# A change to a kernel

A Trainium2 kernel in Tile. Each change is traced through the code before it is run; then its result is given, and at the end why.

## The inputs

From the reference program:

~~~python
kernel_name = 'mk_adj_preln_d2_adj_1024_c7a37e'
def setup_inputs(seed: int = 0):
    np.random.seed(seed)
    _w = jnp.asarray
    def _rec_inputs():
        import jax
        import jax.numpy as jnp
        _gk = jax.random.key(seed)
        x = 7.22e-05 + 1 * jax.random.normal(jax.random.fold_in(_gk, 1), (2708, 1024), jnp.float32)
        _w = (1.0 + jnp.arange(2708, dtype=jnp.float32)) ** -0.5
        _w = _w / _w.mean()
        _pij = jnp.clip(0.0118168 * _w[:, None] * _w[None, :], 0.0, 1.0)
        _a = jax.random.uniform(jax.random.fold_in(_gk, 2), (2708, 2708)) < _pij
        adj = _a.astype(jnp.int32)
        return x, adj
    x, adj = _rec_inputs()
    def _L0_gnn_setup():
        import jax, jax.numpy as jnp
        import numpy as np
        N, D, O = (8192, 1024, 1024)
        key = jax.random.key(seed)
        ks = jax.random.split(key, 6)
        s = 1.0 / np.sqrt(D)
        x = jax.random.normal(ks[0], (N, D), dtype=jnp.float32)
        adj = jax.random.randint(ks[1], (N, N), 0, 2, dtype=jnp.int32)
        Wf = jax.random.normal(ks[2], (D, D), dtype=jnp.float32) * s
        Wg = jax.random.normal(ks[3], (D, D), dtype=jnp.float32) * s
        W = jax.random.normal(ks[4], (D, O), dtype=jnp.float32) * s
        bf = jnp.zeros((D,), dtype=jnp.float32)
        bg = jnp.zeros((D,), dtype=jnp.float32)
        bW = jnp.zeros((O,), dtype=jnp.float32)
        return {'x': x, 'adj': adj, 'Wf': Wf, 'bf': bf, 'Wg': Wg, 'bg': bg, 'W': W, 'bW': bW}
    _L0_gnn_all = _L0_gnn_setup()
    _L0_gnn_in = {k: v for k, v in _L0_gnn_all.items() if k in ('Wf', 'bf', 'Wg', 'bg', 'W', 'bW', )}
    del _L0_gnn_all
    def _L1_gnn_setup():
        import jax, jax.numpy as jnp
        import numpy as np
        N = 8192
        F_IN = 1024
        F_OUT = 1024
        ALPHA = 0.2
        NEG_INF = -9000000000000000.0
        key = jax.random.key(seed)
        k0, k1, k2, k3, k4 = jax.random.split(key, 5)
        input = jax.random.normal(k0, (N, F_IN), dtype=jnp.float32)
        W = jax.random.normal(k1, (F_IN, F_OUT), dtype=jnp.float32) * np.sqrt(2.0 / (F_IN + F_OUT)).astype(np.float32)
        a1 = jax.random.normal(k2, (F_OUT, 1), dtype=jnp.float32) * 0.05
        a2 = jax.random.normal(k3, (F_OUT, 1), dtype=jnp.float32) * 0.05
        adj = jax.random.randint(k4, (N, N), 0, 2, dtype=jnp.int32)
        return {'input': input, 'adj': adj, 'W': W, 'a1': a1, 'a2': a2}
    _L1_gnn_all = _L1_gnn_setup()
    _L1_gnn_in = {k: v for k, v in _L1_gnn_all.items() if k in ('W', 'a1', 'a2', )}
    del _L1_gnn_all
    return {
        "x": x,
        "adj": adj,
        "L0_gnn_Wf": _L0_gnn_in["Wf"],
        "L0_gnn_bf": _L0_gnn_in["bf"],
        "L0_gnn_Wg": _L0_gnn_in["Wg"],
        "L0_gnn_bg": _L0_gnn_in["bg"],
        "L0_gnn_W": _L0_gnn_in["W"],
        "L0_gnn_bW": _L0_gnn_in["bW"],
        "L1_gnn_W": _L1_gnn_in["W"],
        "L1_gnn_a1": _L1_gnn_in["a1"],
        "L1_gnn_a2": _L1_gnn_in["a2"],
    }
~~~

## The kernel

This version passes the check below. Lines that stand in the diff are not repeated here, as marked.

~~~python
from contextlib import ExitStack
import concourse.bass as bass
import concourse.tile as tile
from concourse import mybir
from concourse.masks import make_identity
from concourse._compat import with_exitstack
FP = mybir.dt.float32
BF = mybir.dt.bfloat16
I32 = mybir.dt.int32
AF = mybir.ActivationFunctionType
OP = mybir.AluOpType
AX = mybir.AxisListType
BIG = 2.0 ** 100
EPS = 1e-5
# ... lines 15 to 20 stand in the diff
    tc: tile.TileContext,
    x: bass.AP,
    adj: bass.AP,
    wf: bass.AP,
    bf: bass.AP,
    wg: bass.AP,
    bg: bass.AP,
    w0: bass.AP,
    bw: bass.AP,
    w1: bass.AP,
    a1: bass.AP,
    a2: bass.AP,
    out: bass.AP,
):
# ... lines 35 to 60 stand in the diff
    def slot(name, shape=(P, W), dt=FP):
        return slots.tile(list(shape), dt, tag="slot", name=name)
    def bank(name, shape=(P, W), dt=FP):
# ... lines 64 to 73 stand in the diff
    identb = consts.tile([P, P], BF, name="identb")
    nc.vector.tensor_copy(identb, ident)
    eps = consts.tile([P, 1], FP, name="eps")
    nc.vector.memset(eps, EPS)
    ones = consts.tile([P, 1], FP, name="ones")
    nc.vector.memset(ones, 1.0)
    flip = [0]
# ... lines 81 to 93 stand in the diff
        for cl in cols:
            n = cl.shape[0]
# ... lines 96 to 107 stand in the diff
            for k in range(NC):
                ps = bank("wT_ps")
                for i in range(4):
                    nc.tensor.transpose(ps[:, i * P:(i + 1) * P],
# ... lines 112 to 139 stand in the diff
            ps = bank("M_ps")
            for k in range(NC):
                nc.tensor.matmul(ps, wfT[k][a // 4][:, (a % 4) * P:(a % 4 + 1) * P], wgT[k][b],
# ... lines 143 to 148 stand in the diff
            nc.vector.bn_stats(st[:n, i], xt[:n, i * (D // 2):(i + 1) * (D // 2)])
        mv = stats.tile([P, 2], FP, name="mv")
        nc.vector.bn_aggr(mv[:n], st[:n].rearrange("p a b -> p (a b)"))
        rs = stats.tile([P, 1], FP, name="rs")
        nc.scalar.activation(rs[:n], mv[:n, 1:2], AF.Sqrt, bias=eps[:n])
# ... lines 154 to 163 stand in the diff
            ht = row("h")
            if n < P:
# ... lines 166 to 179 stand in the diff
            ps = bank("h_ps")
            o = 0
            for ht, (_, n) in zip(hts, panels[p]):
                nc.tensor.transpose(ps[:, o:o + n], ht[:n, c * P:(c + 1) * P], ident[:n, :n])
# ... lines 184 to 202 stand in the diff
            for s in range(0, N, 2 * W):
                cw = min(2 * W, N - s)
                a = rows_.tile([P, 2 * W], I32, tag="row", name="adj_i")
                nc.sync.dma_start(a[:n, :cw], adj[r0:r0 + n, s:s + cw])
                m = slot("nm", (P, 2 * W), BF)
# ... lines 208 to 240 stand in the diff
        m = stats.tile([P, 4], FP, name="mcol")
        nc.vector.memset(m, 0.0)
        o = 0
        for i, (_, n) in enumerate(panels[p]):
            nc.tensor.transpose(ps[:n, i * P:i * P + P], acc[:, o:o + n], ident)
            nc.vector.tensor_reduce(m[:n, i:i + 1], ps[:n, i * P:i * P + P], AX.X, OP.max)
            o += n
        return m
    def column_sum_inverse(p, acc):
        ps = bank("sum_ps")
        r = stats.tile([P, 4], FP, name="rcol")
        o = 0
        for i, (_, n) in enumerate(panels[p]):
            nc.tensor.matmul(ps[:n, i:i + 1], acc[:, o:o + n], ones, start=True, stop=True)
# ... lines 255 to 397 stand in the diff
    def take_softmax(p):
        got["sm"] = softmax(p, got["S"], got["m"])
    def take_sums(p, sm):
# ... lines 401 to 428 stand in the diff
        w = width[p]
# ... lines 430 to 476 stand in the diff
def kernel(**inputs):
    import numpy as _np
    import concourse.bacc as _bacc
    import concourse.tile as _tile
    from concourse import mybir as _mybir
    from concourse.bass_utils import run_bass_kernel_spmd as _run
    nc = _bacc.Bacc("TRN2", target_bir_lowering=False, num_devices=1)
    arrays, args = {}, []
    for name in _INS:
        a = _np.ascontiguousarray(inputs[name])
        arrays[f"in_{name}_dram"] = a
        args.append(nc.dram_tensor(f"in_{name}_dram", a.shape, _mybir.dt.from_np(a.dtype), kind="ExternalInput").ap())
    for i, (shape, dtype) in enumerate(_OUTS):
        dt = _mybir.dt.from_np(_np.dtype(dtype))
        args.append(nc.dram_tensor(f"out_{i}_dram", shape, dt, kind="ExternalOutput").ap())
    with _tile.TileContext(nc) as tc:
        kernel_body(tc, *args)
    r = _run(nc, [arrays], core_ids=[0])
    got = tuple(r.results[0][f"out_{i}_dram"] for i in range(len(_OUTS)))
    return got[0]
~~~

## The check

Each version is built for the chip and then run in the instruction-level simulator with its race detector on. The run must end, and the outputs must be finite and agree with the reference within bounds. A version can fail by a data race, a semaphore race, a deadlock, NaN or inf, wrong values, a read of memory that it has not written, or a refusal by the build. The simulator fills memory that was never written with NaN and refuses most reads of bytes that still belong to an earlier tile. Tile gives a tile its slot at its first write; tiles of one tag take their slots in the order in which the code first writes them, while other ready work may be reordered; a deadlock over slots is found when the kernel is built. The race detector takes semaphore waits and drains, with what follows from them, as order. Queue order serves between TensorE's matmuls and transposes, except in the row-tile case below; on another engine it does not order a compute instruction's write after an earlier compute instruction's read, whatever the distance. It also counts as data races, when nothing orders them, two engines on one PSUM bank and 32-partition quadrant, reads included; two matmuls from different row tiles of one tiling mode into one bank and quadrant; and two Pool instructions in which different Q7 cores both read or both write the same 16 partitions, the cores being counted from each operand's start partition. A wait on an engine's compute instruction covers its earlier compute instructions. Most reads of SBUF or PSUM bytes last written under another tensor's name are refused, padding included.

## Change 1, to the kernel above

~~~diff
--- before.py
+++ after.py
@@ -15,6 +15,8 @@
 ALPHA = 0.2
 P = 128
 W = 512
+H = W // 2
+M1, M2, M3, M5, M6, M7, M4 = range(7)
 @with_exitstack
 def kernel_body(
     ctx: ExitStack,
@@ -35,26 +37,41 @@
     nc = tc.nc
     N, D = x.shape
     NC = D // P
-    tiles, panels = [], []
-    left = list(range(0, N, W))
-    n_full = (N // (2 * W)) * 2
-    for p in range(n_full):
-        panels.append([(p * W + i * P, P) for i in range(W // P)])
-    rest, at = N - n_full * W, n_full * W
-    halves = [rest - rest // 2, rest // 2] if rest > W else [rest] if rest else []
-    for hw in halves:
-        panels.append([(at + o, min(P, hw - o)) for o in range(0, hw, P)])
-        at += hw
-    for pt in panels:
-        tiles += pt
+    NH = NC // 2
+    NP = -(-N // W)
+    NP += NP % 2
+    left, panels, at = N, [], 0
+    full = (N - 1) // (2 * W) if N % (2 * W) else N // (2 * W)
+    widths = [W] * (2 * full)
+    rest = N - sum(widths)
+    if rest:
+        assert rest % 2 == 0
+        widths += [rest // 2] * 2
+    for w in widths:
+        assert w % 2 == 0
+        panels.append([(at + o, min(P, w - o)) for o in range(0, w, P)])
+        at += w
+    tiles = [t for q in panels for t in q]
     NT, NP = len(tiles), len(panels)
     first = [sum(len(q) for q in panels[:p]) for p in range(NP)]
-    col0 = [pt[0][0] for pt in panels]
-    width = [sum(n for _, n in pt) for pt in panels]
+    width = widths
+    pair_panels = []
+    p = 0
+    while p < NP:
+        if p + 3 < NP and widths[p] == widths[p + 3]:
+            pair_panels += [(p, p + 2), (p + 1, p + 3)]
+            p += 4
+        else:
+            pair_panels.append((p, p + 1))
+            p += 2
+    pairs = [(first[a] + i, first[b] + i) for a, b in pair_panels for i in range(len(panels[a]))]
+    NQ = len(pairs)
+    pair_of = {t: (q, k) for q, ts in enumerate(pairs) for k, t in enumerate(ts)}
+    rows_of = [tiles[a][1] for a, _ in pairs]
     consts = ctx.enter_context(tc.tile_pool(name="consts", bufs=1))
-    slots = ctx.enter_context(tc.tile_pool(name="slots", bufs=74))
+    slots = ctx.enter_context(tc.tile_pool(name="slots", bufs=82))
     strm = ctx.enter_context(tc.tile_pool(name="strm", bufs=3))
-    rows_ = ctx.enter_context(tc.tile_pool(name="rows", bufs=6))
+    rows_ = ctx.enter_context(tc.tile_pool(name="rows", bufs=5))
     stats = ctx.enter_context(tc.tile_pool(name="stats", bufs=4))
     psum = ctx.enter_context(tc.tile_pool(name="psum", bufs=8, space=bass.MemoryType.PSUM))
     dram = ctx.enter_context(tc.tile_pool(name="dram", bufs=1, space=bass.MemoryType.DRAM))
@@ -64,10 +81,11 @@
         return psum.tile(list(shape), dt, tag="bank", name=name)
     def row(name):
         return rows_.tile([P, D], FP, tag="row", name=name)
-    hT_d = [dram.tile([P, NC, P], FP, name=f"hT_d{t}") for t in range(NT)]
-    q_d = [dram.tile([P, NC, W], FP, name=f"q_d{p}") for p in range(NP)]
-    h_d = [dram.tile([P, NC, NT, P], FP, name=f"h{l}_d") for l in range(2)]
-    mk_d = [dram.tile([P, NT, W], BF, name=f"mk_d{p}") for p in range(NP)]
+    hs_d = [dram.tile([P, 7, len(panels[a]), NH, P], FP, name=f"hs_d{i}") for i, (a, _) in enumerate(pair_panels)]
+    q_d = [dram.tile([P, 7, NH, H], FP, name=f"q_d{p}") for p in range(NP)]
+    hg_d = [dram.tile([P, 7, NH, NQ, P], FP, name=f"hg{l}_d") for l in range(2)]
+    h_d = [[dram.tile([P, D], FP, name=f"h{l}_d{t}") for t in range(NT)] for l in range(2)]
+    mk_d = [dram.tile([P, NQ, 2, W], BF, name=f"mk_d{p}") for p in range(NP)]
     x1_d = [dram.tile([P, D], FP, name=f"x1_d{t}") for t in range(NT)]
     ident = consts.tile([P, P], FP, name="ident")
     make_identity(nc, ident)
@@ -81,13 +99,30 @@
     def copy(o, i):
         flip[0] ^= 1
         (nc.vector.tensor_copy if flip[0] else nc.scalar.copy)(o, i)
+    later, credit = [], [0.0]
+    def behind(us):
+        credit[0] = min(credit[0] + us, 2 * us)
+        while later and credit[0] > 0:
+            cost, go = later.pop(0)
+            credit[0] -= cost
+            go()
+    def flush():
+        while later:
+            later.pop(0)[1]()
     def row_to_all(v, name):
         t = row(name)
         nc.sync.dma_start(t, bass.AP(tensor=v.tensor, offset=v.offset, ap=[[0, P], [1, D]]))
         return t
-    def dot(o, a, b):
-        junk = row("junk")
-        nc.vector.scalar_tensor_tensor(junk[:o.shape[0]], a, 1.0, b, op0=OP.mult, op1=OP.mult, accum_out=o)
+    def dot2(o, ws, b):
+        n = o.shape[0]
+        part = stats.tile([P, 2], FP, name="part")
+        for e in range(2):
+            junk = slot("junk")
+            nc.vector.scalar_tensor_tensor(junk[:n], ws[e], 1.0, b[e], op0=OP.mult, op1=OP.mult,
+                                           accum_out=part[:n, e:e + 1])
+        nc.vector.tensor_add(o, part[:n, 0:1], part[:n, 1:2])
+    def halves(t, n=P):
+        return [t[:n, e * W:(e + 1) * W] for e in range(2)]
     def spread(o, cols):
         ps = bank("sp_ps")
         w = 0
@@ -96,12 +131,12 @@
             nc.tensor.transpose(ps[:, w:w + n], cl.to_broadcast([n, P]), ident[:n, :n])
             w += n
         copy(o, ps[:, :w])
+    def sub(o, a, b):
+        nc.vector.tensor_tensor(o, a, b, OP.subtract)
     def load_half(w, c, e, name):
         t = slot(name)
         nc.sync.dma_start(t, w[c * P:(c + 1) * P, e * W:(e + 1) * W])
         return t
-    def load_rows(w, name):
-        return [[load_half(w, c, e, f"{name}{c}_{e}") for e in range(2)] for c in range(NC)]
     def transposed(ws, name):
         res = [[slot(f"{name}T{k}_{a}") for a in range(2)] for k in range(NC)]
         for a in range(2):
@@ -112,28 +147,19 @@
                                         ws[4 * a + i][k // 4][:, (k % 4) * P:(k % 4 + 1) * P], ident)
                 copy(res[k][a], ps)
         return res
+    wf_s = [[load_half(wf, c, e, f"wf{c}_{e}") for e in range(2)] for c in range(NC)]
     bfb, bgb = row_to_all(bf, "bfb"), row_to_all(bg, "bgb")
-    wf_s = load_rows(wf, "wf")
-    wg_s = load_rows(wg, "wg")
-    def dot2(o, ws, b):
-        part = stats.tile([P, 2], FP, name="part")
-        for e in range(2):
-            junk = slot("junk2")
-            nc.vector.scalar_tensor_tensor(junk, ws[e], 1.0, b[:, e * W:(e + 1) * W], op0=OP.mult, op1=OP.mult,
-                                           accum_out=part[:, e:e + 1])
-        nc.vector.tensor_add(o, part[:, 0:1], part[:, 1:2])
+    wg_s = [[load_half(wg, c, e, f"wg{c}_{e}") for e in range(2)] for c in range(NC)]
     u = consts.tile([P, NC], FP, name="u")
     v = consts.tile([P, NC], FP, name="v")
+    c0 = consts.tile([P, 1], FP, name="c0")
     wfT = transposed(wf_s, "wf")
     wgT = transposed(wg_s, "wg")
     for c in range(NC):
-        dot2(u[:, c:c + 1], wg_s[c], bfb)
-        dot2(v[:, c:c + 1], wf_s[c], bgb)
-    c0 = consts.tile([P, 1], FP, name="c0")
-    dot(c0, bfb, bgb)
-    vb = [slot(f"vb{g}") for g in range(2)]
-    for g in range(2):
-        spread(vb[g], [v[:, 4 * g + i:4 * g + i + 1] for i in range(4)])
+        dot2(v[:, c:c + 1], wf_s[c], halves(bgb))
+    for c in range(NC):
+        dot2(u[:, c:c + 1], wg_s[c], halves(bfb))
+    dot2(c0, halves(bfb), halves(bgb))
     M = [[None, None] for _ in range(NC)]
     for a in range(NC):
         for b in range(2):
@@ -143,6 +169,9 @@
                                  start=(k == 0), stop=(k == NC - 1))
             M[a][b] = slot(f"M{a}_{b}")
             copy(M[a][b], ps)
+    vb = [slot(f"vb{g}") for g in range(2)]
+    for g in range(2):
+        spread(vb[g], [v[:, 4 * g + i:4 * g + i + 1] for i in range(4)])
     def normalize(ht, xt, n):
         st = stats.tile([P, 2, 6], FP, name="bn")
         for i in range(2):
@@ -154,10 +183,26 @@
         nc.vector.reciprocal(rs[:n], rs[:n])
         nc.vector.tensor_scalar(ht[:n], xt[:n], mv[:n, 0:1], rs[:n], op0=OP.subtract, op1=OP.mult)
         nc.vector.tensor_scalar(ht[:n], ht[:n], 0.0, None, op0=OP.max)
-    def store_h(l, t, ht, n):
-        nc.gpsimd.dma_start(h_d[l][:, :, t, :], ht.rearrange("p (c q) -> p c q", q=P))
-    nr = consts.tile([P, NT], FP, name="nr")
-    for p in range(NP):
+    def left_sums(a11, a12, a21, a22):
+        s = [slot(f"ls{i}") for i in range(4)]
+        s1, s2, s3, s4 = (t[:, :a11.shape[1]] for t in s)
+        nc.vector.tensor_add(s1, a21, a22)
+        sub(s2, s1, a11)
+        sub(s3, a11, a21)
+        sub(s4, a12, s2)
+        return {M1: a11, M2: a12, M3: s4, M4: a22, M5: s1, M6: s2, M7: s3}
+    def pair_h(l, t, hb):
+        q, k = pair_of[t]
+        if not k:
+            nc.gpsimd.dma_start(h_d[l][t], hb)
+            return
+        ha = row("ha")
+        nc.sync.dma_start(ha, h_d[l][pairs[q][0]])
+        ls = left_sums(ha[:, :W], hb[:, :W], ha[:, W:], hb[:, W:])
+        for m, s in ls.items():
+            nc.gpsimd.dma_start(hg_d[l][:, m, :, q, :], s.rearrange("p (c d) -> p c d", d=P))
+    r_ = consts.tile([P, NT], FP, name="r")
+    def transposed_h(p):
         hts = []
         for i, (r0, n) in enumerate(panels[p]):
             t = first[p] + i
@@ -166,14 +211,9 @@
                 nc.vector.memset(ht, 0.0)
             nc.sync.dma_start(ht[:n], x[r0:r0 + n, :])
             normalize(ht, ht, n)
-            store_h(0, t, ht, n)
-            part = stats.tile([P, 2], FP, name="part")
-            for e in range(2):
-                junk = slot("junk2")
-                nc.vector.scalar_tensor_tensor(junk[:n], ht[:n, e * W:(e + 1) * W], 1.0, vb[e][:n], op0=OP.mult,
-                                               op1=OP.mult, accum_out=part[:n, e:e + 1])
-            nc.vector.tensor_add(nr[:n, t:t + 1], part[:n, 0:1], part[:n, 1:2])
-            nc.vector.tensor_scalar(nr[:n, t:t + 1], nr[:n, t:t + 1], c0[:n], -1.0, op0=OP.add, op1=OP.mult)
+            dot2(r_[:n, t:t + 1], halves(ht, n), [vb[e][:n] for e in range(2)])
+            nc.vector.tensor_add(r_[:n, t:t + 1], r_[:n, t:t + 1], c0[:n])
+            pair_h(0, t, ht)
             hts.append(ht)
         hp = []
         for c in range(NC):
@@ -184,19 +224,41 @@
                 o += n
             hp.append(slot(f"hp{c}"))
             copy(hp[c][:, :o], ps[:, :o])
-            o = 0
-            for i, (_, n) in enumerate(panels[p]):
-                nc.gpsimd.dma_start(hT_d[first[p] + i][:, c, :n], hp[c][:, o:o + n])
-                o += n
+        return hp
+    def pair_hT(i, ha, hb):
+        a, w = pair_panels[i][0], width[pair_panels[i][0]]
+        nt, part = w // P, w % P
+        for c in range(NH):
+            ls = left_sums(ha[c][:, :w], ha[c + NH][:, :w], hb[c][:, :w], hb[c + NH][:, :w])
+            for m, s in ls.items():
+                nc.gpsimd.dma_start(hs_d[i][:, m, :nt, c, :], s[:, :nt * P].rearrange("p (t j) -> p t j", j=P))
+                if part:
+                    nc.gpsimd.dma_start(hs_d[i][:, m, nt, c, :part], s[:, nt * P:])
+    def project_q(p, hp):
         w = width[p]
+        h = w // 2
+        qs = []
         for b in range(NC):
             ps = bank("q_ps")
             for k in range(NC):
                 nc.tensor.matmul(ps[:, :w], M[k][b // 4][:, (b % 4) * P:(b % 4 + 1) * P], hp[k][:, :w],
                                  start=(k == 0), stop=(k == NC - 1))
-            qt = slot("q_ev")
-            nc.scalar.activation(qt[:, :w], ps[:, :w], AF.Identity, bias=u[:, b:b + 1])
-            nc.gpsimd.dma_start(q_d[p][:, b, :w], qt[:, :w])
+            qs.append(slot(f"q{b}"))
+            nc.scalar.activation(qs[b][:, :w], ps[:, :w], AF.Identity, bias=u[:, b:b + 1])
+        for c in range(NH):
+            lo, hi = qs[c], qs[c + NH]
+            t12, t34 = slot("t12"), slot("t34")
+            sub(t12[:, :h], lo[:, h:w], lo[:, :h])
+            sub(t12[:, h:w], hi[:, h:w], t12[:, :h])
+            sub(t34[:, :h], hi[:, h:w], lo[:, h:w])
+            sub(t34[:, h:w], hi[:, :h], t12[:, h:w])
+            two = lambda t: t[:, :w].rearrange("p (k i) -> p k i", k=2)
+            nc.gpsimd.dma_start(q_d[p][:, M1, c, :h], lo[:, :h])
+            nc.gpsimd.dma_start(q_d[p][:, M2:M3 + 1, c, :h], two(hi))
+            nc.gpsimd.dma_start(q_d[p][:, M5:M6 + 1, c, :h], two(t12))
+            nc.gpsimd.dma_start(q_d[p][:, M7:M4 + 1, c, :h], two(t34))
+    def transposed_mask(p):
+        w = width[p]
         nm = []
         for r0, n in panels[p]:
             pieces = []
@@ -208,33 +270,23 @@
                 nc.vector.tensor_scalar(m[:n, :cw], a[:n, :cw], 0.0, -BIG, op0=OP.is_le, op1=OP.mult)
                 pieces.append(m)
             nm.append(pieces)
-        for t0 in range(0, NT, 2):
+        for q in range(NQ):
             ps = bank("mk_ps", (P, 2, W), BF)
             mt = slot("mk_ev", (P, 2, W), BF)
-            for k in range(2):
-                j0, nj = tiles[t0 + k]
+            for k, t in enumerate(pairs[q]):
+                j0, nj = tiles[t]
                 s, c = divmod(j0, 2 * W)
                 o = 0
                 for i, (_, n) in enumerate(panels[p]):
                     nc.tensor.transpose(ps[:nj, k, o:o + n], nm[i][s][:n, c:c + nj], identb[:n, :n])
                     o += n
-            if tiles[t0][1] == P and tiles[t0 + 1][1] == P:
-                copy(mt[:, :, :w], ps[:, :, :w])
-                nc.gpsimd.dma_start(mk_d[p][:, t0:t0 + 2, :w], mt[:, :, :w])
-            else:
-                for k in range(2):
-                    nj = tiles[t0 + k][1]
-                    copy(mt[:nj, k, :w], ps[:nj, k, :w])
-                    nc.gpsimd.dma_start(mk_d[p][:nj, t0 + k, :w], mt[:nj, k, :w])
-    def load_mask(p, t0):
+            n = rows_of[q]
+            copy(mt[:n, :, :w], ps[:n, :, :w])
+            nc.gpsimd.dma_start(mk_d[p][:n, q, :, :w], mt[:n, :, :w])
+    def load_mask(p, q):
         mt = slot("mask", (P, 2, W), BF)
-        w = width[p]
-        if tiles[t0][1] == P and tiles[t0 + 1][1] == P:
-            nc.sync.dma_start(mt[:, :, :w], mk_d[p][:, t0:t0 + 2, :w])
-        else:
-            for k in range(2):
-                nj = tiles[t0 + k][1]
-                nc.sync.dma_start(mt[:nj, k, :w], mk_d[p][:nj, t0 + k, :w])
+        w, n = width[p], rows_of[q]
+        nc.sync.dma_start(mt[:n, :, :w], mk_d[p][:n, q, :, :w])
         return mt
     def column_max(p, acc):
         ps = bank("mx_ps")
@@ -255,143 +307,226 @@
             nc.vector.reciprocal(r[:n, i:i + 1], ps[:n, i:i + 1])
             o += n
         return r
-    def add_up(sm, t, Pt, w):
-        n, k = tiles[t][1], t % 2
-        if t in (2, 3):
-            nc.vector.tensor_add(sm[k][:, :w], Pt[t - 2][:, :w], Pt[t][:, :w])
-        elif t > 3:
-            nc.vector.tensor_add(sm[k][:n, :w], sm[k][:n, :w], Pt[t][:n, :w])
-    def aggregate(l, p, Pt, then={}):
-        w, G = width[p], NT // 2
-        gT = []
-        for c in range(NC):
-            ps = bank("g_ps")
-            for t0 in range(0, NT, G):
-                hc = strm.tile([P, G, P], FP, tag="hc", name="hc")
-                nc.sync.dma_start(hc, h_d[l][:, c, t0:t0 + G, :])
-                for t in range(t0, t0 + G):
-                    n = tiles[t][1]
-                    nc.tensor.matmul(ps[:, :w], hc[:n, t - t0, :], Pt[t][:n, :w],
-                                     start=(t == 0), stop=(t == NT - 1))
-            g = slot(f"gT{c}")
-            copy(g[:, :w], ps[:, :w])
-            gT.append(g)
-            if c in then:
-                then[c]()
+    def weights_ready(p, q, S, sm, T1):
+        w, n = width[p], rows_of[q]
+        h = w // 2
+        a, b = (S[t] for t in pairs[q])
+        if q == 0:
+            nc.vector.tensor_copy(sm[0][:, :w], a[:, :w])
+            nc.vector.tensor_copy(sm[1][:, :w], b[:, :w])
+        else:
+            nc.vector.tensor_add(sm[0][:n, :w], sm[0][:n, :w], a[:n, :w])
+            nc.vector.tensor_add(sm[1][:n, :w], sm[1][:n, :w], b[:n, :w])
+        if q == NQ - 1:
+            nc.vector.tensor_add(sm[0][:, :w], sm[0][:, :w], sm[1][:, :w])
+        if q % 2 == 0:
+            T1.append(slot("T1"))
+        sub(T1[q // 2][:n, (q % 2) * H:(q % 2) * H + h], a[:n, h:w], a[:n, :h])
+        sub(a[:n, h:w], b[:n, h:w], a[:n, h:w])
+    def aggregate(l, p, S, T1, then={}):
+        w = width[p]
+        h = w // 2
+        gT = [slot(f"gT{c}") for c in range(NC)]
+        lo, hi = slice(0, h), slice(h, w)
+        def right(m, q):
+            n = rows_of[q]
+            a, b = (S[t] for t in pairs[q])
+            return {M1: a[:n, lo], M2: b[:n, lo], M3: b[:n, hi], M5: T1[q // 2][:n, (q % 2) * H:(q % 2) * H + h],
+                    M6: a[:n, lo], M7: a[:n, hi], M4: b[:n, lo]}[m]
+        def product(m, acc, start, evict):
+            for d in range(NH):
+                hc = strm.tile([P, NQ, P], FP, tag="hc", name="hc")
+                nc.sync.dma_start(hc, hg_d[l][:, m, d])
+                for q in range(NQ):
+                    nc.tensor.matmul(acc[d][:, :h], hc[:rows_of[q], q, :], right(m, q), start=(start and q == 0),
+                                     stop=(q == NQ - 1), skip_group_check=True)
+                evict(d)
+                behind(3.0)
+            if m in then:
+                then[m]()
+        m1 = [slot(f"m1_{i}") for i in range(2)]
+        m15 = [slot(f"m15_{i}") for i in range(2)]
+        u2 = [slot(f"u2_{i}") for i in range(2)]
+        part = lambda t, d: t[d // 2][:, (d % 2) * H:(d % 2) * H + h]
+        X = [bank(f"gx{d}") for d in range(NH)]
+        product(M1, X, True, lambda d: nc.scalar.copy(part(m1, d), X[d][:, :h]))
+        for q in range(NQ):
+            n = rows_of[q]
+            a, b = (S[t] for t in pairs[q])
+            sub(a[:n, lo], b[:n, hi], right(M5, q))
+        Y = [bank(f"gy{d}") for d in range(NH)]
+        product(M5, Y, True, lambda d: nc.vector.tensor_add(part(m15, d), Y[d][:, :h], part(m1, d)))
+        product(M2, X, False, lambda d: nc.scalar.copy(gT[d][:, lo], X[d][:, :h]))
+        for q in range(NQ):
+            n = rows_of[q]
+            a, b = (S[t] for t in pairs[q])
+            sub(b[:n, lo], b[:n, lo], a[:n, lo])
+        Z = [bank(f"gz{d}") for d in range(NH)]
+        product(M6, Z, True, lambda d: nc.vector.tensor_add(part(u2, d), Z[d][:, :h], part(m1, d)))
+        product(M3, Y, False, lambda d: nc.vector.tensor_add(gT[d][:, hi], Y[d][:, :h], part(u2, d)))
+        product(M7, Z, False, lambda d: nc.vector.tensor_add(gT[d + NH][:, hi], Z[d][:, :h], part(m15, d)))
+        product(M4, Z, False, lambda d: nc.vector.tensor_add(gT[d + NH][:, lo], Z[d][:, :h], part(m1, d)))
         return gT
-    def project(p, gT, w_d, name, finish):
-        ws = load_rows(w_d, name)
-        o = 0
-        for i, (_, n) in enumerate(panels[p]):
-            pss = []
-            for e in range(2):
-                ps = bank("o_ps")
-                for c in range(NC):
-                    nc.tensor.matmul(ps[:n], gT[c][:, o:o + n], ws[c][e], start=(c == 0), stop=(c == NC - 1))
-                pss.append(ps)
-            finish(first[p] + i, i, pss)
-            o += n
+    def project(p, gT, w_d, name, finish, by_tile):
+        ws = [None, None]
+        nt = len(panels[p])
+        at = [sum(n for _, n in panels[p][:i]) for i in range(nt)]
+        order = [(i, e) for i in range(nt) for e in range(2)] if by_tile else [(i, e) for e in range(2) for i in range(nt)]
+        for i, e in order:
+            n = panels[p][i][1]
+            if ws[e] is None:
+                ws[e] = [load_half(w_d, c, e, name) for c in range(NC)]
+            ps = bank("o_ps")
+            for c in range(NC):
+                nc.tensor.matmul(ps[:n], gT[c][:, at[i]:at[i] + n], ws[e][c], start=(c == 0), stop=(c == NC - 1))
+            finish(first[p] + i, i, e, ps)
+            behind(4.0)
     bwb = [slot(f"bwb{e}") for e in range(2)]
     wab = [[slot(f"wab{k}_{e}") for e in range(2)] for k in range(2)]
-    for e in range(2):
-        nc.sync.dma_start(bwb[e], bass.AP(tensor=bw.tensor, offset=bw.offset + e * W, ap=[[0, P], [1, W]]))
     wa = consts.tile([P, 2, NC], FP, name="wa")
+    f = [consts.tile([P, NT], FP, name=f"f{k}") for k in range(2)]
+    f2s = consts.tile([P, NT], FP, name="f2s")
+    for k in range(2):
+        nc.vector.memset(f[k], 0.0)
     def prepare_layer1():
+        for e in range(2):
+            nc.sync.dma_start(bwb[e], bass.AP(tensor=bw.tensor, offset=bw.offset + e * W, ap=[[0, P], [1, W]]))
         ab = [row_to_all(a, f"ab{k}") for k, a in enumerate((a1, a2))]
         for c in range(NC):
             ws = [load_half(w1, c, e, "w1a") for e in range(2)]
             for k in range(2):
-                dot2(wa[:, k, c:c + 1], ws, ab[k])
+                dot2(wa[:, k, c:c + 1], ws, halves(ab[k]))
+    def prepare_layer1_too():
         for k in range(2):
             for e in range(2):
                 spread(wab[k][e], [wa[:, k, 4 * e + i:4 * e + i + 1] for i in range(4)])
-    f = [consts.tile([P, NT], FP, name=f"f{k}") for k in range(2)]
-    for k in range(2):
-        nc.vector.memset(f[k], 0.0)
-    f2s = consts.tile([P, NT], FP, name="f2s")
     def scores(p):
         w = width[p]
-        q = []
-        for b in range(NC):
-            qt = slot(f"q{b}")
-            nc.sync.dma_start(qt[:, :w], q_d[p][:, b, :w])
-            q.append(qt)
-        nrb = slot("nrb")
-        spread(nrb[:, :w], [nr[:n, first[p] + i:first[p] + i + 1] for i, (_, n) in enumerate(panels[p])])
-        acc = slot("acc")
-        S = []
-        for t in range(NT):
-            n = tiles[t][1]
-            if t % 2 == 0:
-                mk = load_mask(p, t)
-            hT = strm.tile([P, NC, P], FP, tag="hT", name="hT")
-            nc.sync.dma_start(hT[:, :, :n], hT_d[t][:, :, :n])
-            ps = bank("s_ps")
-            for k in range(NC):
-                nc.tensor.matmul(ps[:n, :w], hT[:, k, :n], q[k][:, :w], start=(k == 0), stop=(k == NC - 1))
-            s = slot(f"S{t}")
-            nc.vector.tensor_tensor(s[:n, :w], ps[:n, :w], nrb[:n, :w], OP.max)
-            nc.vector.tensor_tensor(s[:n, :w], s[:n, :w], mk[:n, t % 2, :w], OP.add)
-            S.append(s)
-            if t == 1:
-                nc.vector.tensor_tensor(acc[:, :w], S[0][:, :w], S[1][:, :w], OP.max)
-            elif t > 1:
-                nc.vector.tensor_tensor(acc[:n, :w], acc[:n, :w], s[:n, :w], OP.max)
-        return S, acc
+        h = w // 2
+        lo, hi = slice(0, h), slice(h, w)
+        B = [[slot(f"qb{m}_{g}", (P, 2, H)) for g in range(NH // 2)] for m in range(7)]
+        for m in (M1, M6, M5, M7, M2, M4, M3):
+            for g in range(NH // 2):
+                nc.sync.dma_start(B[m][g][:, :, :h], q_d[p][:, m, 2 * g:2 * g + 2, :h])
+        rb = slot("rb")
+        spread(rb[:, :w], [r_[:n, first[p] + i:first[p] + i + 1] for i, (_, n) in enumerate(panels[p])])
+        acc = [slot(f"acc{k}") for k in range(2)]
+        S = [None] * NT
+        for q in range(NQ):
+            n = rows_of[q]
+            i, j = next((i, pairs[q][0] - first[a]) for i, (a, _) in enumerate(pair_panels)
+                        if first[a] <= pairs[q][0] < first[a] + len(panels[a]))
+            mk = load_mask(p, q)
+            sa, sb = slot("Sa"), slot("Sb")
+            S[pairs[q][0]], S[pairs[q][1]] = sa, sb
+            def product(m, ps, start):
+                A = slot("As", (P, NH, P))
+                nc.sync.dma_start(A[:, :, :n], hs_d[i][:, m, j, :, :n])
+                for k in range(NH):
+                    nc.tensor.matmul(ps[:n, :h], A[:, k, :n], B[m][k // 2][:, k % 2, :h], start=(start and k == 0),
+                                     stop=(k == NH - 1), skip_group_check=True)
+            X, Y, Z = (bank(f"s{k}") for k in "xyz")
+            m1, t = slot("sm1"), slot("st")
+            product(M1, X, True)
+            for s in (lo, hi):
+                nc.vector.tensor_add(m1[:n, s], X[:n, :h], rb[:n, s])
+            product(M6, Z, True)
+            nc.vector.tensor_add(t[:n, lo], Z[:n, :h], m1[:n, hi])
+            product(M5, Y, True)
+            nc.vector.tensor_add(t[:n, hi], Y[:n, :h], m1[:n, hi])
+            product(M7, Z, False)
+            nc.vector.tensor_add(sb[:n, hi], Z[:n, :h], t[:n, hi])
+            product(M2, X, False)
+            nc.vector.tensor_add(sa[:n, lo], X[:n, :h], rb[:n, lo])
+            product(M4, Z, False)
+            nc.vector.tensor_add(sb[:n, lo], Z[:n, :h], m1[:n, lo])
+            product(M3, Y, False)
+            nc.vector.tensor_add(sa[:n, hi], Y[:n, :h], t[:n, lo])
+            for k, s in enumerate((sa, sb)):
+                nc.vector.scalar_tensor_tensor(s[:n, :w], s[:n, :w], 0.0, mk[:n, k, :w], op0=OP.max, op1=OP.add)
+            for k, s in enumerate((sa, sb)):
+                if q == 0:
+                    nc.vector.tensor_copy(acc[k][:, :w], s[:, :w])
+                else:
+                    nc.vector.tensor_tensor(acc[k][:n, :w], acc[k][:n, :w], s[:n, :w], OP.max)
+            behind(4.0)
+        nc.vector.tensor_tensor(acc[0][:, :w], acc[0][:, :w], acc[1][:, :w], OP.max)
+        return S, acc[0]
     def softmax(p, S, m):
         w = width[p]
         mb = slot("mb")
         spread(mb[:, :w], [m[:n, i:i + 1] for i, (_, n) in enumerate(panels[p])])
-        sm = [slot(f"sm{k}") for k in range(2)]
-        for t in range(NT):
-            n = tiles[t][1]
-            nc.vector.tensor_tensor(S[t][:n, :w], S[t][:n, :w], mb[:n, :w], OP.subtract)
-            nc.scalar.activation(S[t][:n, :w], S[t][:n, :w], AF.Exp)
-            if t >= 2:
-                add_up(sm, t - 2, S, w)
-        for t in (NT - 2, NT - 1):
-            add_up(sm, t, S, w)
-        nc.vector.tensor_add(sm[0][:, :w], sm[0][:, :w], sm[1][:, :w])
-        return sm[0]
+        sm, T1 = [slot(f"sm{k}") for k in range(2)], []
+        def exps(q):
+            n = rows_of[q]
+            for t in pairs[q]:
+                sub(S[t][:n, :w], S[t][:n, :w], mb[:n, :w])
+                nc.scalar.activation(S[t][:n, :w], S[t][:n, :w], AF.Exp)
+        def step(q):
+            def go():
+                if q < NQ:
+                    exps(q)
+                if q:
+                    weights_ready(p, q - 1, S, sm, T1)
+            return go
+        for q in range(NQ + 1):
+            later.append((3.5, step(q)))
+        return sm[0], T1
     mx = [None] * NP
-    def running_max(t0):
-        for p in range(NP):
-            mk = load_mask(p, t0)
-            w = width[p]
-            for t in (t0, t0 + 1):
-                n = tiles[t][1]
-                if t == 0:
-                    mx[p] = slot(f"mx{p}")
-                    nc.vector.tensor_scalar(mx[p][:, :w], mk[:, 0, :w], f[1][:, 0:1], None, op0=OP.add)
-                else:
-                    nc.vector.scalar_tensor_tensor(mx[p][:n, :w], mk[:n, t % 2, :w], f[1][:n, t:t + 1], mx[p][:n, :w],
-                                                   op0=OP.add, op1=OP.max)
+    def running_max(q):
+        def step(p):
+            def go():
+                mk = load_mask(p, q)
+                w, n = width[p], rows_of[q]
+                for k, t in enumerate(pairs[q]):
+                    if q == 0 and k == 0:
+                        mx[p] = slot(f"mx{p}")
+                        nc.vector.tensor_scalar(mx[p][:, :w], mk[:, 0, :w], f[1][:, t:t + 1], None, op0=OP.add)
+                    else:
+                        nc.vector.scalar_tensor_tensor(mx[p][:n, :w], mk[:n, k, :w], f[1][:n, t:t + 1], mx[p][:n, :w],
+                                                       op0=OP.add, op1=OP.max)
+            return go
+        return [(1.3, step(p)) for p in range(NP)]
     def finish0(r):
-        def go(t, i, pss):
+        xs = {}
+        def go(t, i, e, ps):
             r0, n = tiles[t]
-            xt = row("x_res")
-            nc.sync.dma_start(xt[:n], x[r0:r0 + n, :])
-            for e in range(2):
-                xe = xt[:n, e * W:(e + 1) * W]
-                nc.gpsimd.tensor_add(xe, xe, bwb[e][:n])
-                nc.vector.scalar_tensor_tensor(xe, pss[e][:n], r[:n, i:i + 1], xe, op0=OP.mult, op1=OP.add)
+            if t not in xs:
+                xs[t] = row("x_res")
+                if n < P:
+                    nc.vector.memset(xs[t], 0.0)
+                nc.sync.dma_start(xs[t][:n], x[r0:r0 + n, :])
+                for k in range(2):
+                    nc.gpsimd.tensor_add(xs[t][:n, k * W:(k + 1) * W], xs[t][:n, k * W:(k + 1) * W], bwb[k][:n])
+            xt = xs[t]
+            xe = xt[:n, e * W:(e + 1) * W]
+            nc.vector.scalar_tensor_tensor(xe, ps[:n], r[:n, i:i + 1], xe, op0=OP.mult, op1=OP.add)
+            if e == 0:
+                return
             nc.gpsimd.dma_start(x1_d[t][:n], xt[:n])
-            hn = row("hn")
-            if n < P:
-                nc.vector.memset(hn, 0.0)
-            normalize(hn, xt, n)
-            store_h(1, t, hn, n)
-            for k in range(2):
-                part = stats.tile([P, 2], FP, name="part")
-                for e in range(2):
-                    junk = slot("junk2")
-                    nc.vector.scalar_tensor_tensor(junk[:n], hn[:n, e * W:(e + 1) * W], 1.0, wab[k][e][:n], op0=OP.mult,
-                                                   op1=OP.mult, accum_out=part[:n, e:e + 1])
-                nc.vector.tensor_add(f[k][:n, t:t + 1], part[:n, 0:1], part[:n, 1:2])
-            nc.vector.tensor_scalar(f2s[:n, t:t + 1], f[1][:n, t:t + 1], ALPHA, None, op0=OP.mult)
-            if t % 2:
-                running_max(t - 1)
+            def norm():
+                normalize(xt, xt, n)
+            def dots():
+                for k in range(2):
+                    dot2(f[k][:n, t:t + 1], halves(xt, n), [wab[k][e][:n] for e in range(2)])
+                nc.vector.tensor_scalar(f2s[:n, t:t + 1], f[1][:n, t:t + 1], ALPHA, None, op0=OP.mult)
+            later.append((3.5, norm))
+            later.append((3.0, dots))
+            later.append((2.6, lambda: pair_h(1, t, xt)))
+            q, k = pair_of[t]
+            if k:
+                later.extend(running_max(q))
         return go
+    hps = {}
+    last = pair_panels[-1]
+    for i, (a, b) in enumerate(pair_panels):
+        hps[a], hps[b] = transposed_h(a), transposed_h(b)
+        pair_hT(i, hps[a], hps[b])
+        if (a, b) != last:
+            for p in (a, b):
+                project_q(p, hps.pop(p))
+            for p in (a, b):
+                transposed_mask(p)
     got = {}
     def take_max(p):
         got["m"] = column_max(p, got["acc"])
@@ -401,28 +536,39 @@
         got["r"] = column_sum_inverse(p, sm)
     got["S"], got["acc"] = scores(0)
     take_max(0)
-    take_softmax(0)
+    for p in last:
+        project_q(p, hps.pop(p))
+        if p == last[0]:
+            take_softmax(0)
+            flush()
+    for p in last:
+        transposed_mask(p)
     prepare_layer1()
     for p in range(NP):
-        Pt, sm, then = got["S"], got["sm"], {}
+        S, (sm, T1), then = got["S"], got["sm"], {}
         if p + 1 < NP:
             got["S"], got["acc"] = scores(p + 1)
-            then = {0: lambda p=p: take_max(p + 1), 1: lambda p=p: take_softmax(p + 1)}
-        then[NC - 2] = lambda p=p, sm=sm: take_sums(p, sm)
-        gT = aggregate(0, p, Pt, then)
-        project(p, gT, w0, "w0_", finish0(got["r"]))
+        if p == 0:
+            prepare_layer1_too()
+        flush()
+        if p + 1 < NP:
+            then = {M1: lambda p=p: take_max(p + 1), M2: lambda p=p: take_softmax(p + 1)}
+        then[M3] = lambda p=p, sm=sm: take_sums(p, sm)
+        gT = aggregate(0, p, S, T1, then)
+        project(p, gT, w0, "w0_", finish0(got["r"]), p == NP - 1)
+    flush()
     def shifts1(p):
         k, t0 = len(panels[p]), first[p]
-        M1 = column_max(p, mx[p])[:, :k]
+        top = column_max(p, mx[p])[:, :k]
         f1 = f[0][:, t0:t0 + k]
         z, m, c = (stats.tile([P, 4], FP, name=nm)[:, :k] for nm in ("z", "m1", "none"))
-        nc.vector.tensor_add(z, f1, M1)
+        nc.vector.tensor_add(z, f1, top)
         nc.vector.scalar_tensor_tensor(m, z, ALPHA, z, op0=OP.mult, op1=OP.max)
-        nc.vector.tensor_scalar(c, M1, -BIG / 2, None, op0=OP.is_ge)
+        nc.vector.tensor_scalar(c, top, -BIG / 2, None, op0=OP.is_ge)
         nc.vector.tensor_mul(m, m, c)
-        nc.vector.tensor_scalar(c, M1, -BIG / 2, -BIG, op0=OP.is_lt, op1=OP.mult)
+        nc.vector.tensor_scalar(c, top, -BIG / 2, -BIG, op0=OP.is_lt, op1=OP.mult)
         nc.vector.tensor_add(m, m, c)
-        nc.vector.tensor_sub(z, f1, m)
+        sub(z, f1, m)
         nc.vector.scalar_tensor_tensor(m, f1, ALPHA, m, op0=OP.mult, op1=OP.subtract)
         return z, m
     def weights1(p, z, m):
@@ -430,47 +576,57 @@
         ub, vb1 = slot("ub"), slot("vb1")
         spread(ub[:, :w], [z[:n, i:i + 1] for i, (_, n) in enumerate(panels[p])])
         spread(vb1[:, :w], [m[:n, i:i + 1] for i, (_, n) in enumerate(panels[p])])
-        sm = [slot(f"sm{k}") for k in range(2)]
-        Pt = []
-        for t in range(NT):
-            n = tiles[t][1]
-            if t % 2 == 0:
-                mk = load_mask(p, t)
-            y, s = slot("y"), slot(f"P{t}")
-            nc.vector.tensor_scalar(y[:n, :w], vb1[:n, :w], f2s[:n, t:t + 1], None, op0=OP.add)
-            nc.vector.scalar_tensor_tensor(s[:n, :w], ub[:n, :w], f[1][:n, t:t + 1], y[:n, :w], op0=OP.add, op1=OP.max)
-            nc.vector.tensor_tensor(s[:n, :w], s[:n, :w], mk[:n, t % 2, :w], OP.add)
-            nc.scalar.activation(s[:n, :w], s[:n, :w], AF.Exp)
-            Pt.append(s)
-            if t >= 2:
-                add_up(sm, t - 2, Pt, w)
-        for t in (NT - 2, NT - 1):
-            add_up(sm, t, Pt, w)
-        nc.vector.tensor_add(sm[0][:, :w], sm[0][:, :w], sm[1][:, :w])
-        return Pt, sm[0]
+        sm, T1, S = [slot(f"sm{k}") for k in range(2)], [], [None] * NT
+        def exps(q):
+            n = rows_of[q]
+            mk = load_mask(p, q)
+            for k, t in enumerate(pairs[q]):
+                y, s = slot("y"), slot("P")
+                S[t] = s
+                nc.vector.tensor_scalar(y[:n, :w], vb1[:n, :w], f2s[:n, t:t + 1], None, op0=OP.add)
+                nc.vector.scalar_tensor_tensor(s[:n, :w], ub[:n, :w], f[1][:n, t:t + 1], y[:n, :w], op0=OP.add, op1=OP.max)
+                nc.vector.tensor_tensor(s[:n, :w], s[:n, :w], mk[:n, k, :w], OP.add)
+                nc.scalar.activation(s[:n, :w], s[:n, :w], AF.Exp)
+        def step(q):
+            def go():
+                if q < NQ:
+                    exps(q)
+                if q:
+                    weights_ready(p, q - 1, S, sm, T1)
+            return go
+        for q in range(NQ + 1):
+            later.append((5.5, step(q)))
+        return S, sm[0], T1
     def finish1(r):
-        def go(t, i, pss):
+        os = {}
+        def go(t, i, e, ps):
             r0, n = tiles[t]
-            xt, o = row("x1_res"), row("o")
-            nc.sync.dma_start(xt[:n], x1_d[t][:n])
-            for e in range(2):
-                nc.scalar.activation(o[:n, e * W:(e + 1) * W], pss[e][:n], AF.Relu, scale=r[:n, i:i + 1])
-            nc.vector.tensor_add(o[:n], o[:n], xt[:n])
-            nc.gpsimd.dma_start(out[r0:r0 + n, :], o[:n])
+            if t not in os:
+                os[t] = row("o"), row("x1_res")
+                nc.sync.dma_start(os[t][1][:n], x1_d[t][:n])
+            o, xt = (a[:n, e * W:(e + 1) * W] for a in os[t])
+            nc.scalar.activation(o, ps[:n], AF.Relu, scale=r[:n, i:i + 1])
+            nc.vector.tensor_add(o, o, xt)
+            nc.gpsimd.dma_start(out[r0:r0 + n, e * W:(e + 1) * W], o)
         return go
     def take_shifts(p):
         got["zm"] = shifts1(p)
     def take_weights(p):
-        got["P"], got["sm"] = weights1(p, *got["zm"])
+        got["P"] = weights1(p, *got["zm"])
     take_shifts(0)
     take_weights(0)
+    flush()
+    take_shifts(1)
     for p in range(NP):
-        Pt, sm, then = got["P"], got["sm"], {}
+        (S, sm, T1), then = got["P"], {}
         if p + 1 < NP:
-            then = {0: lambda p=p: take_shifts(p + 1), 1: lambda p=p: take_weights(p + 1)}
-        then[NC - 2] = lambda p=p, sm=sm: take_sums(p, sm)
-        gT = aggregate(1, p, Pt, then)
-        project(p, gT, w1, "w1_", finish1(got["r"]))
+            then = {M2: lambda p=p: take_weights(p + 1)}
+        then[M3] = lambda p=p, sm=sm: take_sums(p, sm)
+        if p + 2 < NP:
+            then[M7] = lambda p=p: take_shifts(p + 2)
+        gT = aggregate(1, p, S, T1, then)
+        project(p, gT, w1, "w1_", finish1(got["r"]), True)
+        flush()
 _INS = ["x", "adj", "L0_gnn_Wf", "L0_gnn_bf", "L0_gnn_Wg", "L0_gnn_bg", "L0_gnn_W", "L0_gnn_bW",
         "L1_gnn_W", "L1_gnn_a1", "L1_gnn_a2"]
 _OUTS = [((2708, 1024), "float32")]
~~~

### Trace

1. Hunks in order.
- Constants `H`, `M1..M4` (M1=0, M2=1, M3=2, M5=3, M6=4, M7=5, M4=6).
- Panels and pairs are rebuilt; `slots` 74 to 82, `rows` 6 to 5.
- DRAM tiles `hs_d`, `q_d`, `hg_d`, `h_d`, `mk_d` get new shapes.
- New `later`/`behind`/`flush`, `halves`, `sub`; `dot2` is rewritten and `dot` is gone.
- Weight set-up is reordered; `left_sums`, `pair_h`, `pair_hT`, `project_q` are new.
- Masks go by pair.
- `aggregate` and `scores` become seven-product forms; `weights_ready` replaces `add_up`, and `project` takes its weights by half.
- Softmax, running max, norms and layer 1 weights are deferred.

2. Shapes. `full = 2707 // 1024 = 2`, so widths are 512 x 4, rest 660, then 330, 330. NP=6, NT=22 (last panels 128, 128, 74). `pair_panels` = (0,2), (1,3), (4,5), as `widths[0] == widths[3]`. NQ=11, and both tiles of a pair have equal rows; `rows_of` is 128 except 74 at q=10. Tiles of panel 5 start at 2378, 2506, 2634: columns 330, 458, 586 of the third mask piece, whose width is 660. None straddles a piece.

3. SBUF. Before: 74·2048 + 6·4096 + 3·5632 (`hc`) + 3·4096 (`hT`) = 205312 B. After: 82·2048 + 5·4096 + 3·5632 = 205312 B. The `hT` tag is gone, and `r` replaces `nr` at equal size. The small pools keep their tags. The total is unchanged, so it fits.

4. Is the algebra of `scores` right? Left: S1=A21+A22, S2=S1-A11, S3=A11-A21, S4=A12-S2. In `project_q`, `t12` holds T1=B12-B11 and T2=B22-T1; `t34` holds T3=B22-B12 and B21-T2. Slices `M2:M3+1`, `M5:M6+1`, `M7:M4+1` put B21,B22 / T1,T2 / T3,-T4 at 1,2 / 3,4 / 5,6, matching the constants. Outputs: `sa[lo]`=M1+M2, `sa[hi]`=M5+M3+M6+M1, `sb[hi]`=M6+M7+M1+M5, `sb[lo]`=M6+M7+M1+M4'. All four are correct, each with the matching half of `rb`.

5. The old form was `max(ps, -r)`; the new one is `max(ps + r, 0)`. They differ by r, constant down a column, and the column softmax removes it. A masked entry is -2^100 plus a small number; exp gives 0, or 1 for a fully masked column, as before.

6. `aggregate` overwrites S in place. `weights_ready` sums a and b first, then stores T1 and makes `a[hi]` = b[hi]-a[hi] (T3). After M1, `a[lo]` = b[hi]-T1 (T2). M2 reads `b[lo]` untouched, then `b[lo]` = b[lo]-T2. M3 reads b[hi], M7 T3, M4 the new b[lo]. Evictions give M1+M2, M5+M3+M6+M1, M6+M7+M15 and M6+M7+M4'+M1. Correct. Tile tracks the write-after-read edges on S.

7. PSUM accumulation goes on after a read: X is read after M1, then M2 has `start=False`. The Trainium skill's PSUM page says that a matmul clears bits only by its first-matmul flag, that `last_mm` clears nothing, and that a synchronised mid-group read is allowed. Each group is alone in its bank: X[d], Y[d], Z[d] and the score banks are separate tiles. Nothing restarts Z before M7 or M4. Every DVE add has one PSUM input, the other in SBUF.

8. Banks. `aggregate`: X 4 (M1..M2), Y 4 (M5..M3), Z 4 (M6..M4). `then[M1]` uses one beside X: 5. Y beside X: 8. `then[M2]` runs after X is dead: 4+1. Z and Y: 8. `then[M3]` runs after Y is dead: 4+1. Layer 1's `then[M7]` has 4+1. Deferred steps use no bank. Eight suffice.

9. Rows with 5 buffers. `transposed_h(2)`: four `h` rows live until the transposes, plus `ha`: 5. Layer 0 `project`: four `x_res` rows stay until their deferred `pair_h`, plus `ha`: 5. `scores` and `aggregate` write no row, and `flush()` before `aggregate` drains the queue before the next `project`. `finish1` by tile needs two. `prepare_layer1` needs two. It closes at the limit.

10. Slots. Set-up: 4·16 weight tiles and junk, 65. `scores(0)`: M 16, `hps` 16, B 14, rb 1, acc 2, S 22, mk, A, m1, t: 75.
Does the softmax queue reach into the next scores? Twelve steps of 3.5 against sixteen `behind(3.0)` after M2 (48): done within `aggregate`, so `mb` and `sm[1]` are dead.
`scores(4)` in trip p=3: S 22, T1 6, sm 1, bwb 2, wab 4, mx 6 = 41. At q=9: B 14, rb 1, acc 2, S' 20, mk, m1, t, A: 81.

11. Deferred `pair_h` can run in `behind(4.0)` after q=9. Project(2) queued 16.9 per tile, 67.6 in all, and tile 11's `pair_h` starts at 57.2, with about 60 paid by then. mk, m1, t, A are dead, so 41+14+1+2+20 = 78, plus four `left_sums` slots = 82. Exactly the pool. At q=10 the B pairs die as their products finish (S' 22 arrives after eight are gone), so less is needed. `scores(5)` repeats this with the same numbers; `scores(2)` and `scores(3)` come before `mx` exists.

12. `aggregate` at p=3: before M5 ends 67; T1 dies after M5. At M7: base 12, S 22, S' 22, gT 8, m1 2, m15 2, mb 1, sm' 2, T1' up to 6 = 77. Layer 1 aggregate stays near 75; its `project` with 16 weight halves near 62. Every wait for a slot is on instructions earlier in code order, so no cycle.

13. Unwritten reads? `hc` loads all 128 partitions of `hg_d`; for 74-row tiles `ht` and `xs[t]` are memset before loading, `ha` is loaded full from a full `h_d` write, and the sums cover 128 rows. `hs_d` for w=330 is written as two blocks and `:part` = 74; `A[:, :, :n]` reads that. `mk_d` is read on `:n`, written on `:n`. T1[5]'s second half is neither written nor read. `sm` starts full at q=0.

14. Order of producers. `pair_h` with k=1 reads a tile of panel 0, 1 or 4, stored earlier. `running_max(q)` follows the dots of both tiles in the FIFO, and q=0 comes first (tile 8). `wab` is written before project(0)'s finish. Masks of panels 4 and 5 are made before any later `scores`. Closures `norm`, `dots` and the lambda bind locals of one `go` call. `got["r"]` is set by `then[M3]` before `finish0(got["r"])`. Layer 1 takes shifts(1) before M2 and shifts(p+2) at M7; each is used later.

15. BF16 mask transposes have even counts (128, 74) at even offsets, so the skill's paired-word rule for transposes leaves each element in place.

16. Rounding: seven-product fp32 sums enlarge the error a few times, around 1e-4 on scores of tens at worst; weights are at most 1. The bound itself is not printed, but this looks small.

17. Forecast: no fault is established. The riskiest access is the `left_sums` write after q=9 of `scores(4)`, needing the 82nd slot; `bufs=82` closes it. A pass is expected, with the exact slot and row counts as the remaining risk.

Verdict before the run: it passes the check (chance of passing: 85 in 100).

### Result

The version passed the check. It also gave the right result on a Trainium2 chip.

## Why change 1 passed

A near version deadlocked:

~~~text
DeadlockException: Deadlock detected!
Tile sp_ps_13745 (needed by I-13746, InstMatmult from kernel.py::131) is waiting for a slot of tag 'bank' of pool 'psum' (bufs=8); all of that tag's slots are held by gx0_13590, gx1_13591, gx2_13592, gx3_13593, gy0_13594, gy1_13595, gy2_13596, gy3_13597.
Tile hc_13960 (needed by I-13961, InstDMACopy from kernel.py::339) is waiting for a slot of tag 'hc' (without tag= or offset=, a tile's tag is its name) of pool 'strm' (bufs=3); all of that tag's slots are held by hc_13881, hc_13914, hc_13928.
If the tiles on a line above must be live at the same time, raise bufs= for their tag or give some of them another tag.
[cut]
~~~

From that version to this one (the hunks that bear on the fault; 5 others are left out):

~~~diff
--- before.py
+++ after.py
@@ -616,9 +617,12 @@
     take_weights(0)
     flush()
+    take_shifts(1)
     for p in range(NP):
         (S, sm, T1), then = got["P"], {}
         if p + 1 < NP:
-            then = {M1: lambda p=p: take_shifts(p + 1), M5: lambda p=p: take_weights(p + 1)}
-        then[M7] = lambda p=p, sm=sm: take_sums(p, sm)
+            then = {M2: lambda p=p: take_weights(p + 1)}
+        then[M3] = lambda p=p, sm=sm: take_sums(p, sm)
+        if p + 2 < NP:
+            then[M7] = lambda p=p: take_shifts(p + 2)
         gT = aggregate(1, p, S, T1, then)
         project(p, gT, w1, "w1_", finish1(got["r"]), True)
~~~

The easiest break is layer 1's `then = {M2: lambda p=p: take_weights(p + 1)}`. `take_weights` calls `spread`, which fills an `sp_ps` bank and copies it into `ub`, of tag `slot`. By the end of M2, `gT[0]` to `gT[3]` have been first written and X fully read, so banks come free.

The near version ran `take_weights` at M5, with X and Y holding all eight banks, as the message lists. Counting ids from `gx0_13590` through M1, `take_shifts`, the subs and M5 gives 13745, exactly this first `sp_ps`. X is released only when M2's `nc.scalar.copy(gT[d][:, lo], ...)` reads it. That copy first writes `gT`, of the same tag as `ub` and later in code, so it likely queues behind `ub`, which waits for `sp_ps`: a cycle. The ids agree: `hc_13881`, `hc_13914`, `hc_13928` and the waiting `hc_13960` are M6's four loads. M2's loads are past, and M6 lacks its Z banks.

The rules are the stated Tile ones: a slot at first write, in code order within a tag. By them, moving `Y = [...]` alone alters no slot order. Layer 0's `take_max` at M5 first writes no `slot` tile, so it likely did not close this cycle. The first is not shown by a run.

The trace in hindsight. The forecast was right. Step 8 decided it: "`then[M2]` runs after X is dead".

False:
- Step 8, "4+1" for `then[M2]`: layer 1 calls `spread` twice, so up to 4+2, still within eight.
- Step 9, "`scores` and `aggregate` write no row": a deferred `pair_h`, run by `behind(4.0)` in `scores`, writes `ha`; step 11 relies on that.
- Step 10, "81": 41+14+1+2+20+4 = 82, already the whole pool.

Step 12's "so no cycle" was asserted, without following the order of `ub` and `gT` in tag `slot`. Step 16 guessed at the bound. The result settles the doubts about slot count, row count and rounding.

To carry over. When a callback that takes a PSUM bank is placed between products whose accumulators fill all eight, check that one accumulator's last read comes earlier in code; if it comes later, check that it does not first write a tile of the same tag as a tile waiting on the callback's bank.
